# A change to a kernel

A Trainium2 kernel in raw Bass. Each change is traced through the code before it is run; then its result is given, and at the end why.

## The inputs

The reference program's inputs, by name, type and shape:

~~~text
x: float32 [50000, 128]
src: int32 [25000]
dst: int32 [25000]
edge_attr_64: float32 [25000, 64]
L0_gnn_W: float32 [128, 128]
L0_gnn_b: float32 [128]
L1_gnn_w1: float32 [320, 128]
L1_gnn_b1: float32 [128]
L1_gnn_w2: float32 [128, 128]
L1_gnn_b2: float32 [128]
L1_gnn_wg: float32 [320, 128]
L1_gnn_bg: float32 [128]
L1_gnn_wu: float32 [256, 128]
L1_gnn_bu: float32 [128]
~~~

## The kernel

This version passes the check below. Parts that the changes do not touch are left out, as marked.

~~~python
import numpy as np
import concourse.bass as bass
from concourse import mybir
from contextlib import ExitStack
F32, I32, F16, BF16 = mybir.dt.float32, mybir.dt.int32, mybir.dt.float16, mybir.dt.bfloat16
ALU, ACT = mybir.AluOpType, mybir.ActivationFunctionType
def gnn_kernel(nc, x, src, dst, edge_attr, W, b, w1, b1, w2, b2, wg, bg, wu, bu, out):
    P = 128
    N, D = x.shape
    E = src.shape[0]
    DE = edge_attr.shape[1]
    K = P - 2
    GT = 4
    T_REAL = -(-E // K)
    T = -(-T_REAL // (2 * GT)) * 2 * GT
    G = T // GT
    STEPS = G // 2
    R = 5
    RSTEPS = G // R
    assert RSTEPS * R == G
    SLOTS = T * P
    LAST_ROWS = E - (T_REAL - 1) * K
    NODE_GROUP = GT * P
    NG = -(-N // NODE_GROUP)
    NG_LAST_P = (N - (NG - 1) * NODE_GROUP) // GT
    PAIRS = NG // 2
    assert NG % 2 == 0 and 2 * STEPS == PAIRS + 1 and (N - (NG - 1) * NODE_GROUP) % GT == 0
    HI = -(-N // P)
    HC = -(-HI // P)
    NO_KEY = 65535.0
    SKIP = 70000.0
    FAR = 1.0e6
    EPS = 1e-5
    C1_TILES = T_REAL - P
    def dram(name, shape, dt):
        return nc.dram_tensor(name, shape, dt, kind="Internal").ap()
# ... lines 37 to 41 left out
    def slots_of(tab, g):
        return tab[bass.ds(g * (GT * P), GT * P), :].rearrange("(t s) d -> s t d", s=P)
    def nodes_of(tab, g, base=0, parts=P):
        return tab[bass.ds(g * NODE_GROUP + base, parts * GT), :].rearrange("(p j) d -> p (j d)", j=GT)
    ctx = ExitStack()
    with ctx:
        def sb(name, shape, dt=F32):
            return ctx.enter_context(nc.sbuf_tensor(name, shape, dt))
        def sem(name):
            return ctx.enter_context(nc.semaphore(name))
        bank = [ctx.enter_context(nc.psum_tensor(f"bank{i}", [P, 512], F32)) for i in range(8)]
        ident = sb("ident", [P, P])
        before = sb("before", [P, P])
# ... lines 55 to 71 left out
        plain_h = sb("plain_h", [P, D])
# ... lines 73 to 76 left out
        QK, QS, QD, QB, QF, QL = range(6)
# ... lines 78 to 104 left out
        s_consts, s_mask0, s_load, s_idx_ld, s_chain = (sem(n) for n in ("s_consts", "s_mask0", "s_load", "s_idx_ld", "s_chain"))
        s_prefill, s_pe0, s_act0 = (sem(n) for n in ("s_prefill", "s_pe0", "s_act0"))
# ... lines 107 to 114 left out
        def view(area, slots, *shape):
            lo = taken[area]
            taken[area] += slots
            assert taken[area] <= 38
            v_ = room[:, lo * GT * D:(lo + slots) * GT * D]
            if shape[0] == "rows":
                return v_.rearrange("p (u e) -> p u e", u=slots)
            if shape[0] == "tiles":
                return v_.rearrange("p (t d) -> p t d", d=D)
            return v_.rearrange("p (u t d) -> p u t d", u=slots, t=GT)
# ... lines 125 to 130 left out
        PT = 2 * GT
        ACT_TILES = 6
        nx, nz, nx1, nh, nz2, nout = ([view(0, 2, "tiles") for _ in range(2)] for _ in range(6))
# ... lines 134 to 136 left out
            def __init__(self, name, n):
                self.st = sb(name + "_st", [P, n, 6])
                self.tmp = sb(name + "_tmp", [P, 4, n])
                self.mean, self.var, self.mhalf, self.rstd = (sb(name + t, [P, n]) for t in ("_mean", "_var", "_mhalf", "_rstd"))
# ... lines 141 to 143 left out
        sN = {n: sem("n_" + n) for n in ("z1", "st1", "norm", "x1", "T", "Tev", "O", "h", "z2", "out", "out_v")}
        sN_x, sN_x1st, sN_outst = ([sem(f"n_{n}_{q}") for q in range(2)] for n in ("x", "x1st", "outst"))
# ... lines 146 to 150 left out
        AT = (0, 1, 0, 1, 2)
# ... lines 152 to 171 left out
        def steps(eng, body, count=STEPS):
            body(0)
            with eng.Fori(1, count - 1) as s:
                body(s)
            body(count - 1)
        assert STEPS % 2 == 1 and PAIRS == 2 * STEPS - 1
        HALF = STEPS // 2
        def steps_h(eng, body):
            body(0, 0, 0)
            body(1, 0, 1)
            body(2, 1, 0)
            with eng.Fori(1, HALF) as i:
                body(i * 2 + 1, i, 1)
                body(i * 2 + 2, i + 1, 0)
        def turns_a(j, q):
            return j - HALF - (1 - q)
        def steps_a(eng, body, start=0):
            for s in range(start, 5):
                body(s, (s + STEPS) // 2, (s + STEPS) % 2)
            with eng.Fori(2, HALF - 1) as i:
                body(i * 2 + 1, i + HALF + 1, 0)
                body(i * 2 + 2, i + HALF + 1, 1)
            body(STEPS - 2, 2 * HALF, 0)
            body(STEPS - 1, 2 * HALF, 1)
        def first(s):
            return isinstance(s, int) and s == 0
        def before_pair(k, n):
            return isinstance(k, int) and k < n
        def free(eng, semaphore, g, back):
            if not (isinstance(g, int) and g < back):
                eng.wait_ge(semaphore, g - back + 1)
        def back3(u):
            return next(d for d in range(1, R + 1) if AT[(u - d) % R] == AT[u])
        class Chain:
            def __init__(self, eng, semaphore, share=0):
                self.eng, self.semaphore, self.share, self.base, self.used = eng, semaphore, share, 0, 0
            def begin(self, s):
                self.base, self.used = s * self.share, 0
            def link(self, ins, beside=None, n=0):
                self.used += 1
                ins.then_inc(self.semaphore, 1)
                if beside is not None:
                    beside(n)
                self.eng.wait_ge(self.semaphore, self.base + self.used)
            def end(self):
                assert self.used <= self.share, self.used
                if self.used < self.share:
                    self.eng.sem_inc(self.semaphore, self.share - self.used)
        def inv_sqrt(chain, y, v_, mhalf, tmp, beside=None, n=0):
            nc.vector.tensor_scalar(mhalf, v_, -0.5, None, ALU.mult)
            chain.link(nc.vector.tensor_scalar(y.bitcast(I32), v_.bitcast(I32), -0.5, float(0x5F3759DF), ALU.mult, ALU.add), beside, n)
            for i in range(3):
                chain.link(nc.vector.tensor_tensor(tmp, y, y, ALU.mult), beside, n + 3 * i + 1)
                chain.link(nc.vector.tensor_tensor(tmp, tmp, mhalf, ALU.mult), beside, n + 3 * i + 2)
                chain.link(nc.vector.scalar_tensor_tensor(y, tmp, 1.5, y, ALU.add, ALU.mult), beside, n + 3 * i + 3)
        @block.vector
        def _(v):
# ... lines 229 to 258 left out
            nc.vector.tensor_tensor(rows[:, QB, :, 1:K], key[:, :, 1:K], key[:, :, 0:K - 1], ALU.not_equal)
            nc.vector.tensor_tensor(run_last[:, :, K - 1:K], key[:, :, K - 1:K], next_f[:, :].unsqueeze(2), ALU.not_equal)
            link(nc.vector.tensor_tensor(run_last[:, :, 0:K - 1], key[:, :, 0:K - 1], key[:, :, 1:K], ALU.not_equal))
            nc.vector.tensor_tensor(scan_in[:, :, :], rows[:, QB, :, 0:K], edge_f[:, :, :], ALU.mult)
            link(nc.vector.scalar_tensor_tensor(scan_in2[:, :, :], edge_f[:, :, :], 1.0 - FAR, run_last[:, :, :], ALU.add, ALU.mult))
            link(nc.vector.tensor_scalar(scan_in2[:, :, :], scan_in2[:, :, :], FAR, None, ALU.add))
            for c in range(2):
                nc.vector.tensor_tensor_scan(scan_lo[:, c, :], scan_in[:, c, :], scan_in[:, c, :], 0.0, ALU.max, ALU.max)
                nc.vector.tensor_tensor_scan(scan_hi[:, c, ::-1], scan_in2[:, c, ::-1], scan_in2[:, c, ::-1], FAR, ALU.min, ALU.min)
                nc.vector.tensor_scalar(rows[:, QF, c, 0:K], key[:, c, 0:K], key[:, c, 0:1], None, ALU.is_equal)
                nc.vector.tensor_scalar(rows[:, QL, c, 0:K], key[:, c, 0:K], key[:, c, K - 1:K], None, ALU.is_equal)
            nc.vector.tensor_tensor(tile_flags[:, :, 0:1], key[:, :, 0:1], prev_f[:, :].unsqueeze(2), ALU.is_equal)
            link(nc.vector.tensor_tensor(tile_flags[:, :, 1:2], key[:, :, 0:1], key[:, :, K - 1:K], ALU.is_equal))
            mark["scans"] = prep.used
# ... lines 273 to 286 left out
            for c in range(2):
                nc.vector.tensor_scalar(scan_lo[:, c, :], scan_lo[:, c, :], run_carry[:, 0, c:c + 1], None, ALU.max)
                ins = nc.vector.tensor_scalar(scan_hi[:, c, :], scan_hi[:, c, :], run_carry[:, 1, c:c + 1], None, ALU.min)
            link(ins)
            nc.vector.memset(rows[:, QD, :, K:P], 0.5)
# ... lines 292 to 300 left out
            nc.vector.tensor_copy(idx_src[:, :], cols[:, QS, :])
            nc.vector.tensor_scalar(hi_i[:, :], ckey, 0.5 - P / 2, 1.0 / P, ALU.add, ALU.mult)
            nc.vector.reciprocal(weight1[:, :], cols[:, QD, :])
            nc.vector.tensor_scalar(tmp_c[:, :], cols[:, QD, :], 1.0, None, ALU.max)
            link(nc.vector.tensor_scalar(valid[:, :], ckey, NO_KEY, None, ALU.is_lt))
            mark["deg"] = prep.used
            nc.vector.tensor_tensor(idx_dst[:, :], ckey, valid[:, :], ALU.mult)
            nc.vector.tensor_tensor(cols[:, QB, :], cols[:, QB, :], valid[:, :], ALU.mult)
            nc.vector.tensor_copy(hi_f[:, :], hi_i[:, :])
            link(nc.vector.scalar_tensor_tensor(weight1[:, :], weight1[:, :], 0.5, valid[:, :], ALU.mult, ALU.mult))
            link(nc.vector.scalar_tensor_tensor(lo_f[:, :], hi_f[:, :], -float(P), ckey, ALU.mult, ALU.add))
            link(nc.vector.scalar_tensor_tensor(cols[:, QB, :], ckey, -SKIP, cols[:, QB, :], ALU.add, ALU.mult))
            nc.vector.tensor_scalar(idx_out[:, :], cols[:, QB, :], SKIP, None, ALU.add)
            inv_sqrt(prep, rdst[:, :], tmp_c[:, :], half_c[:, :], scr_c[:, :])
            link(nc.vector.tensor_tensor(rdst[:, :], rdst[:, :], valid[:, :], ALU.mult))
            mark["idx"] = prep.used
            v.wait_ge(s_load, 16 * 16)
            link(nc.vector.tensor_copy(bias_part[:, :, :], bias_in[:, :, :]))
            nc.vector.tensor_scalar(bias3[:, :, :], bias_part[:, :, :], third_m[:, 0:1], None, ALU.mult)
            link(nc.vector.tensor_tensor(bias_rest[:, :, :], bias_in[:, :, :], bias_part[:, :, :], ALU.subtract))
            for n in (1, 2):
                link(nc.vector.tensor_copy(bias_part[:, :, :], bias_rest[:, :, :]))
                for w in range(4):
                    nc.vector.scalar_tensor_tensor(bias3[:, w, :], bias_part[:, w, :], third_m[:, n:n + 1], bias3[:, w, :], ALU.mult, ALU.add)
                link(nc.vector.tensor_tensor(bias_rest[:, :, :], bias_rest[:, :, :], bias_part[:, :, :], ALU.subtract))
            v.wait_ge(s_wt, 1)
            link(nc.vector.tensor_copy(WT[:, :], bank[6][:, 0:P]))
            mark["weights"] = prep.used
            v.wait_ge(s_act0, 1)
            def sums(nm, lo, hi, beside=lambda i: None):
                tmp, st = nm.tmp, nm.st
                nc.vector.tensor_tensor(tmp[:, 0, lo:hi], st[:, lo:hi, 1], st[:, lo:hi, 4], ALU.add)
                nc.vector.tensor_tensor(tmp[:, 1, lo:hi], st[:, lo:hi, 1], st[:, lo:hi, 4], ALU.subtract)
                chain.link(nc.vector.tensor_tensor(tmp[:, 2, lo:hi], st[:, lo:hi, 2], st[:, lo:hi, 5], ALU.add), beside, 0)
                nc.vector.tensor_scalar(nm.mean[:, lo:hi], tmp[:, 0, lo:hi], 0.5, None, ALU.mult)
                chain.link(nc.vector.scalar_tensor_tensor(tmp[:, 3, lo:hi], tmp[:, 1, lo:hi], D / 4.0, tmp[:, 1, lo:hi], ALU.mult, ALU.mult), beside, 1)
                chain.link(nc.vector.tensor_tensor(tmp[:, 3, lo:hi], tmp[:, 3, lo:hi], tmp[:, 2, lo:hi], ALU.add), beside, 2)
                chain.link(nc.vector.tensor_scalar(nm.var[:, lo:hi], tmp[:, 3, lo:hi], 1.0 / D, EPS, ALU.mult, ALU.add), beside, 3)
                inv_sqrt(chain, nm.rstd[:, lo:hi], nm.var[:, lo:hi], nm.mhalf[:, lo:hi], tmp[:, 0, lo:hi], beside, 4)
            def stats(nm, at, z, n):
                for t in range(n):
                    ins = nc.vector.bn_stats(nm.st[:, at + t, :], z[:, t, :])
                return ins
            def normalize(nm, at, dest, z, n):
                for t in range(n):
                    ins = nc.vector.tensor_scalar(dest[:, t, :], z[:, t, :], nm.mean[:, at + t:at + t + 1],
                                                  nm.rstd[:, at + t:at + t + 1], ALU.subtract, ALU.mult)
                return ins
            def first_sum(j, q):
                k = j * 2 + q
                v.wait_ge(sN_x[q], 32 * (j + 1))
                if not before_pair(k, 2):
                    v.wait_ge(sN["x1"], 2 * (k - 1))
                nc.vector.tensor_tensor(nz[q], nx[q], plain_h[:, :].unsqueeze(1).to_broadcast([P, PT, D]),
                                        ALU.add).then_inc(sN["z1"], 1)
            def first_stat(k, q, t):
                if t == 0:
                    v.wait_ge(sN["z1"], k + 1)
                ins = nc.vector.bn_stats(norm_n.st[:, t, :], nz[q][:, t, :])
                if t == PT - 1:
                    ins.then_inc(sN["st1"], 1)
            def nodes(j, q, here=True, ahead=True, beside=lambda i: None, shared=False):
                k = j * 2 + q
                there = not before_pair(k, 2)
                if there:
                    v.wait_ge(sN["h"], 2 * (k - 1))
                    if not before_pair(k, 4):
                        v.wait_ge(sN["out"], k - 3)
                    if shared and not before_pair(k, STEPS + 2):
                        v.wait_ge(sN["out_v"], k - 1 - STEPS)
                    nc.vector.tensor_tensor(nz2[q], nx1[q], nh[q], ALU.add).then_inc(sN["z2"], 1)
                    v.wait_ge(sN["z2"], k - 1)
                    chain.link(stats(norm_n, PT, nz2[q], PT))
                if here:
                    v.wait_ge(sN["st1"], k + 1)
                lo, hi = 0 if here else PT, 2 * PT if there else PT
                if not before_pair(k, 2):
                    v.wait_ge(sN["x1"], 2 * (k - 1))
                if not before_pair(k, 4):
                    v.wait_ge(sN["out"], k - 3)
                if shared and not before_pair(k, STEPS + 1):
                    v.wait_ge(sN["out_v"], k - STEPS)
                def beside_sums(i):
                    if ahead:
                        if i == 3:
                            first_sum(j + q, 1 - q)
                        if 5 <= i < 5 + PT:
                            first_stat(k + 1, 1 - q, i - 5)
                    beside(i)
                norm_n.rstd = rstd_n[q]
                sums(norm_n, lo, hi, beside_sums)
                nc.vector.scalar_tensor_tensor(shift_n[q][:, lo:hi], norm_n.mean[:, lo:hi], -1.0, norm_n.rstd[:, lo:hi],
                                               ALU.mult, ALU.mult).then_inc(sN["norm"], 1)
                if shared:
                    v.wait_ge(sN_outst[q], 32 * (j - 1))
                    normalize(norm_n, PT + ACT_TILES, nout[q][:, ACT_TILES:PT, :], nz2[q][:, ACT_TILES:PT, :],
                              PT - ACT_TILES).then_inc(sN["out_v"], 1)
            for u in range(R):
                nc.vector.tensor_copy(ids_b[:, u, :], idx_dst[:, u * GT:(u + 1) * GT]).then_inc(sB["ids"], 1)
            def hot(s, u, t):
                g = s * 2 + u
                if t == 0 and not first(s):
                    v.wait_ge(s_hot_used, g - 1)
                at = g * GT + t
                nc.vector.tensor_scalar(hot_lo[:, u, t, :], iota_h[:, 0:P], lo_f[:, bass.ds(at, 1)], None, ALU.is_equal)
                ins = nc.vector.tensor_scalar(hot_hi[:, u, t, :], iota_h[:, :], hi_f[:, bass.ds(at, 1)], None, ALU.is_equal)
                if t == GT - 1:
                    ins.then_inc(s_hot, 1)
            chain = Chain(v, sem("s_chain_h"), share=16)
            def step_h(s, j, q):
                def beside(i):
                    if 1 <= i <= 2 * GT:
                        hot(s, (i - 1) // GT, (i - 1) % GT)
                chain.begin(s)
                nodes(j, q, True, True, beside)
                chain.end()
            first_sum(0, 0)
            for t in range(PT):
                first_stat(0, 0, t)
            steps_h(v, step_h)
            chain = Chain(v, sem("s_chain_a"), share=18)
            def edge_weights(s, turn_, q):
                for u in range(2):
                    g = s * 2 + u
                    slot = 2 * q + u
                    v.wait_ge(sA_tab[slot], 64 * (turn_ + 1))
                    free(v, sA["part"], g, 4)
                    nc.vector.tensor_copy(idx_x1[:, bass.ds(g * GT, GT)], tabs[:, slot, :, 1])
                    nc.vector.tensor_tensor(weight0[0:K, bass.ds(g * GT, GT)], tabs[0:K, slot, :, 0],
                                            rdst[0:K, bass.ds(g * GT, GT)], ALU.mult).then_inc(sA["w"], 1)
                for u in range(2):
                    g = s * 2 + u
                    v.wait_ge(sA["w"], g + 1)
                    nc.vector.tensor_tensor(flw[:, 2 * q + u, :, :], firstlast[:, bass.ds(g * GT, GT), :],
                                            weight0[:, bass.ds(g * GT, GT)].unsqueeze(2).to_broadcast([P, GT, 2]),
                                            ALU.mult).then_inc(sA["flw"], 1)
            def step_a(s, j, q):
                chain.begin(s)
                end = isinstance(s, int)
                nodes(j, q, not (end and s == STEPS - 1), not (end and s >= STEPS - 2), shared=True)
                if not (end and s < 2):
                    edge_weights(s - 2, turns_a(j, q) - 1, q)
                chain.end()
            step_a(0, HALF, 1)
            v.wait_ge(s_pe0, 4)
            link(nc.vector.tensor_copy(tab[:, 0, :], bank[7][:, 0:HI]))
            mark["counts"] = prep.used
            nc.vector.tensor_scalar(tab[:, 4, :], tab[:, 0, :], 1.0, None, ALU.max)
            link(nc.vector.tensor_scalar(tab[:, 7, :], node_i[:, :], float(SLOTS), None, ALU.add))
            inv_sqrt(prep, tab[:, 5, :], tab[:, 4, :], tab[:, 8, :], tab[:, 6, :])
            v.wait_ge(s_pe0, 5)
            link(nc.vector.tensor_copy(tab[:, 1, :], bank[6][:, 0:HI]))
            link(nc.vector.tensor_tensor_scan(tab[:, 2, :], ones[:, 0:HI], tab[:, 1, :], 0.0, ALU.mult, ALU.add))
            link(nc.vector.tensor_tensor(tab[:, 3, :], tab[:, 2, :], tab[:, 1, :], ALU.subtract))
            link(nc.vector.tensor_tensor(tab[:, 3, :], tab[:, 3, :], bank[5][:, 0:HI], ALU.add))
            link(nc.vector.tensor_scalar(tab_i[:, :], tab[:, 3, :], 0.5 - K / 2, 1.0 / K, ALU.add, ALU.mult))
            link(nc.vector.tensor_copy(tab[:, 6, :], tab_i[:, :]))
            link(nc.vector.scalar_tensor_tensor(tab[:, 3, :], tab[:, 6, :], float(P - K), tab[:, 3, :], ALU.mult, ALU.add))
            link(nc.vector.tensor_tensor(tab[:, 6, :], tab[:, 3, :], tab[:, 7, :], ALU.subtract))
            link(nc.vector.scalar_tensor_tensor(tab[:, 6, :], tab[:, 0, :], 0.0, tab[:, 6, :], ALU.is_gt, ALU.mult))
            link(nc.vector.tensor_tensor(tab[:, 6, :], tab[:, 6, :], tab[:, 7, :], ALU.add))
            mark["tab"] = prep.used
            v.wait_ge(s_pe0, 6)
# ... lines 464 to 471 left out
            chain.begin(STEPS)
            nodes(STEPS, 0, False, False, shared=True)
            edge_weights(STEPS - 2, HALF - 1, 0)
            edge_weights(STEPS - 1, HALF, 1)
            def select(S, keys, weights, s, u, s_key, s_used, s_out):
                g = s * R + u
                v.wait_ge(s_key[u], 16 * (s + 1))
                free(v, s_used, g, R)
                for t in range(GT):
                    at = g * GT + t
                    ins = nc.vector.tensor_scalar(S[:, u, t, :], keys[:, u, t * P:(t + 1) * P], cols[:, QK, bass.ds(at, 1)],
                                                  weights[:, bass.ds(at, 1)], ALU.is_equal, ALU.mult)
                ins.then_inc(s_out, 1)
            def take_ids_b(s, u):
                nc.vector.tensor_copy(ids_b[:, u, :], idx_dst[:, bass.ds((s * R + u) * GT, GT)]).then_inc(sB["ids"], 1)
            def take_ids_d(s, u):
                nc.vector.tensor_copy(ids_d[:, u, :], idx_out[:, bass.ds((s * R + u) * GT, GT)]).then_inc(sD["ids"], 1)
            def edge_layer(begin, early, late, after_residual, before_norm, keys, S, weights, xd, h, z, dest, sem_of, s_key, s_xd, xd_count, s_st, st_count, s_done):
                def residual(s, u):
                    g = s * R + u
                    v.wait_ge(s_xd[u], xd_count * (s + 1))
                    v.wait_ge(sem_of["h"], g + 1)
                    free(v, s_done, g, R)
                    nc.vector.tensor_tensor(z[:, u, :, :], xd[:, u, :, :], h[:, u, :, :], ALU.add).then_inc(sem_of["z"], 1)
                    after_residual(s, u)
                def statistics(s, u):
                    v.wait_ge(sem_of["z"], s * R + u + 1)
                    return stats(norm_e, u * GT, z[:, u, :, :], GT)
                def norms(s, u, count):
                    for w in range(u, u + count):
                        if not (isinstance(s, int) and s == 0):
                            v.wait_ge(s_st[w], st_count * s)
                        before_norm(s, w)
                        normalize(norm_e, w * GT, dest[:, w, :, :], z[:, w, :, :], GT).then_inc(s_done, 1)
                def step(s, batches=((0, R),), ahead=True):
                    chain.begin(s)
                    behind = not first(s)
                    for u in range(R):
                        if ahead:
                            select(S, keys, weights, s, u, s_key, sem_of["A"], sem_of["S"])
                        if not behind:
# ... lines 513 to 548 left out
            def next_ids_b(s, u):
                if not (isinstance(s, int) and s == RSTEPS - 1):
                    take_ids_b(s + 1, u)
            edge_layer(False, ((0, R),), ((0, 3), (3, R - 3)), next_ids_b, lambda s, u: None, *layer_b)
            def product_c(g, u, n):
                v.wait_ge(sC["M"], g + 1)
                if n is not None:
                    v.wait_ge(sC_st[u], 16 * n)
                nc.vector.tensor_tensor(cm[:, u, :, :], bank[5][:, :].rearrange("p (t d) -> p t d", t=GT),
                                        bias_in[:, B_B2, :].unsqueeze(1).to_broadcast([P, GT, D]), ALU.add).then_inc(sC["mb"], 1)
                v.wait_ge(sC["mb"], g + 1)
                v.wait_ge(sC["g"], g + 1)
                nc.vector.scalar_tensor_tensor(cm[:, u, :, :], cg[:, u, :, :], 1.0, cm[:, u, :, :], ALU.add, ALU.mult).then_inc(sC["m"], 1)
            def step_c(s):
                for u in range(2):
# ... lines 564 to 588 left out
        def _(act):
            def turn():
                act.sem_inc(s_act_turn, 1)
            act.wait_ge(s_load, 16 * 16)
            nc.scalar.activation(plain_h[:, :], bias_in[:, B_B, :], ACT.Tanh).then_inc(s_act0, 1)
            def keep_part(g, u, s_part, s_partev, b0):
                act.wait_ge(s_part, g + 1)
                turn()
                nc.scalar.activation(part[:, :, bass.ds(g * GT, GT)].rearrange("p a t -> p t a"),
                                     bank[b0 + u][:, 0:2 * GT].rearrange("p (t a) -> p t a", a=2), ACT.Copy).then_inc(s_partev, 1)
            def nodes(j, q, here=True, shared=False):
                k = j * 2 + q
                act.wait_ge(sN["norm"], k + 1)
                if here:
                    if not before_pair(k, 2):
                        act.wait_ge(sN_x1st[q], 32 * j)
                    turn()
                    for t in range(PT):
                        ins = nc.scalar.activation(nx1[q][:, t, :], nz[q][:, t, :], ACT.Identity, bias=shift_n[q][:, t:t + 1],
                                                   scale=rstd_n[q][:, t:t + 1])
                        if t % GT == GT - 1:
                            ins.then_inc(sN["x1"], 1)
                def keep_turned(w):
                    act.wait_ge(sN["T"], 2 * k + w + 1)
                    if not before_pair(k, 2):
                        act.wait_ge(sN["O"], 2 * k + w - 3)
                    nc.scalar.activation(nx1T[q][:, w, :], bank[w][:, :], ACT.Copy).then_inc(sN["Tev"], 1)
                def second_norm(lo, hi):
                    for t in range(lo, hi):
                        ins = nc.scalar.activation(nout[q][:, t, :], nz2[q][:, t, :], ACT.Identity,
                                                   bias=shift_n[q][:, PT + t:PT + t + 1], scale=rstd_n[q][:, PT + t:PT + t + 1])
                    return ins
                there = not before_pair(k, 2)
                if here:
                    keep_turned(0)
                if there:
                    if not before_pair(k, 4):
                        act.wait_ge(sN_outst[q], 32 * (j - 1))
                    turn()
                    second_norm(0, GT)
                if here:
                    keep_turned(1)
                if there:
                    second_norm(GT, ACT_TILES if shared else PT).then_inc(sN["out"], 1)
                if here:
                    if there:
                        act.wait_ge(sN["z2"], k - 1)
                    for w in range(2):
                        act.wait_ge(sN["O"], 2 * k + w + 1)
                        nc.scalar.activation(nh[q][:, w * GT:(w + 1) * GT, :].rearrange("p t d -> p (t d)"), bank[2 + w][:, :],
                                             ACT.Silu).then_inc(sN["h"], 1)
            steps_h(act, lambda s, j, q: nodes(j, q))
            def step_a(s, j, q):
                nodes(j, q, not (isinstance(s, int) and s == STEPS - 1), True)
                for u in range(2):
                    if not (isinstance(s, int) and s < 3):
                        keep_part(s * 2 - 6 + u, u, sA["part"], sA["partev"], 4)
# ... lines 646 to 649 left out
            def tanh_b(g, u):
                act.wait_ge(sB["O"], g + 1)
                free(act, sB["z"], g, R)
                nc.scalar.activation(bh[:, u, :, :].rearrange("p t d -> p (t d)"), bank[3 + AT[u]][:, :], ACT.Tanh).then_inc(sB["h"], 1)
            def step_b(s):
                for u in range(R):
                    g = s * R + u
                    act.wait_ge(sB["A"], g + 1)
                    free(act, sB["O"], g, back3(u))
                    nc.scalar.activation(baT[:, AT[u], :], bank[AT[u]][:, :], ACT.Copy).then_inc(sB["Aev"], 1)
                    if not (first(s) and u == 0):
                        tanh_b(g - 1, (u - 1) % R)
# ... lines 662 to 666 left out
            def gates_c(g, u):
                early = isinstance(g, int) and g < 2
                act.wait_ge(sC["H"], g + 1)
                if not early:
                    act.wait_ge(sC["M"], g - 1)
                nc.scalar.activation(chT[:, u, :], bank[3][:, :], ACT.Silu, bias=b1c[:, 0:1]).then_inc(sC["h"], 1)
                act.wait_ge(sC["G"], g + 1)
                if not early:
                    act.wait_ge(sC["m"], g - 1)
                nc.scalar.activation(cg[:, u, :, :].rearrange("p t d -> p (t d)"), bank[4][:, :], ACT.Tanh, scale=0.5).then_inc(sC["g"], 1)
            def step_c(s):
                for u in range(2):
                    g = s * 2 + u
                    act.wait_ge(sC["T"], g + 1)
                    if not first(s):
                        act.wait_ge(sC["G"], g - 1)
                    nc.scalar.activation(csT[:, u, :], bank[0][:, :], ACT.Copy).then_inc(sC["sT"], 1)
                    nc.scalar.activation(ceT[0:DE, u, :], bank[2][0:DE, :], ACT.Copy).then_inc(sC["eT"], 1)
                    if not (first(s) and u == 0):
                        gates_c(g - 1, 1 - u)
                    if not first(s):
                        keep_part(g - 2, u, sC["part"], sC["partev"], 6)
# ... lines 689 to 695 left out
            def silu_d(g, u):
                act.wait_ge(sD["O"], g + 1)
                free(act, sD["z"], g, R)
                nc.scalar.activation(dh[:, u, :, :].rearrange("p t d -> p (t d)"), bank[6 + u % 2][:, :], ACT.Silu).then_inc(sD["h"], 1)
            def step_d(s):
                for u in range(R):
                    g = s * R + u
                    free(act, sD["O"], g, back3(u))
                    act.wait_ge(sD["T"], g + 1)
                    nc.scalar.activation(dxT[:, AT[u], :], bank[3 + AT[u]][:, :], ACT.Copy).then_inc(sD["Tev"], 1)
                    act.wait_ge(sD["A"], g + 1)
                    nc.scalar.activation(daT[:, AT[u], :], bank[AT[u]][:, :], ACT.Copy).then_inc(sD["Aev"], 1)
                    if not (first(s) and u == 0):
                        silu_d(g - 1, (u - 1) % R)
# ... lines 710 to 715 left out
        def _(pe):
            mm = nc.tensor.matmul
            def transpose(dest, src_, parts=P):
                return nc.tensor.transpose(dest, src_, ident[0:parts, 0:parts])
# ... lines 720 to 729 left out
            for a in range(2):
                for c in range(2):
                    transpose(bank[2][:, 2 * a + c:2 * a + c + 1], line_ex[0:1, a, c * P:(c + 1) * P], 1)
            mm(bank[3][:, :], ones[0:1, 0:P], line[0:1, 2:4, :].rearrange("o a b -> o (a b)"), start=True, stop=True).then_inc(s_pe0, 1)
            pe.wait_ge(s_chain, mark["rows"])
            for n in range(6):
# ... lines 736 to 740 left out
            def bias_mm(dest, n):
                return mm(dest, onesb[:, :], bias3[:, n, :].unsqueeze(1).to_broadcast([P, GT, D]), start=True, stop=False)
            def tile_at(t):
                return slice(t * P, (t + 1) * P)
            def nodes(j, q):
                k = j * 2 + q
                for w in range(2):
                    pe.wait_ge(sN["x1"], 2 * k + w + 1)
                    if not before_pair(k, 1):
                        pe.wait_ge(sN["Tev"], 2 * k + w - 1)
                    for t in range(GT):
                        ins = transpose(bank[w][:, tile_at(t)], nx1[q][:, w * GT + t, :])
                    ins.then_inc(sN["T"], 1)
                for w in range(2):
                    pe.wait_ge(sN["Tev"], 2 * k + w + 1)
                    if not before_pair(k, 1):
                        pe.wait_ge(sN["h"], 2 * k + w - 1)
                    bias_mm(bank[2 + w][:, :], B_BU)
                    for t in range(GT):
                        ins = mm(bank[2 + w][:, tile_at(t)], nx1T[q][:, w, tile_at(t)], wux[:, :], start=False, stop=t == GT - 1)
                    ins.then_inc(sN["O"], 1)
            def step_h(s, j, q):
                for u in range(2):
                    pe.wait_ge(s_hot, s * 2 + u + 1)
                    for t in range(GT):
                        ins = mm(bank[7][:, 0:HI], hot_lo[0:K, u, t, :], hot_hi[0:K, u, t, :], start=False, stop=False)
                    ins.then_inc(s_hot_used, 1)
                nodes(j, q)
            steps_h(pe, step_h)
            mm(bank[7][:, 0:HI], zerosb[:, 0:P], zerosb[:, 0:HI], start=False, stop=True).then_inc(s_pe0, 1)
            pe.wait_ge(s_chain, mark["counts"])
            mm(bank[5][:, 0:HI], before[:, :], tab[:, 0, :], start=True, stop=True)
            mm(bank[6][:, 0:HI], ones[:, 0:P], tab[:, 0, :], start=True, stop=True).then_inc(s_pe0, 1)
            pe.wait_ge(s_chain, mark["tab"])
            for c in range(HC):
# ... lines 776 to 780 left out
            def parts_a(s, turn_, q):
                for u in range(2):
                    g = s * 2 + u
                    slot = 2 * q + u
                    pe.wait_ge(sA_xs[slot], 16 * (turn_ + 1))
                    pe.wait_ge(sA["flw"], g + 1)
                    if not first(s):
                        pe.wait_ge(sA["partev"], g - 1)
                    for t in range(GT):
                        ins = mm(bank[4 + u][:, 2 * t:2 * t + 2], axs[:, slot, t, :], flw[:, slot, t, :], start=t == 0, stop=t == GT - 1)
                    ins.then_inc(sA["part"], 1)
            def step_a(s, j, q):
                if not (isinstance(s, int) and s < 3):
                    parts_a(s - 3, turns_a(j, 1 - q) - (1 if q else 2), 1 - q)
                if not (isinstance(s, int) and s == STEPS - 1):
                    nodes(j, q)
# ... lines 797 to 800 left out
            def carry_mm(s_cpe):
                pe.wait_ge(s_cpe, 1)
                for a in range(2):
                    for c in range(2):
                        ins = transpose(bank[6][:, (2 * a + c) * P:(2 * a + c + 1) * P], carry[:, a, c * P:(c + 1) * P])
                ins.then_inc(s_cpe, 1)
            carry_mm(s_cpe0)
            def out_b(g, u):
                pe.wait_ge(sB["Aev"], g + 1)
                free(pe, sB["h"], g, back3(u))
                o = bank[3 + AT[u]]
                bias_mm(o[:, :], B_B)
                for t in range(GT):
                    ins = mm(o[:, tile_at(t)], baT[:, AT[u], tile_at(t)], WT[:, :], start=False, stop=t == GT - 1)
                ins.then_inc(sB["O"], 1)
            def step_b(s):
                for u in range(R):
                    g = s * R + u
                    pe.wait_ge(sB_xs[u], 16 * (s + 1))
                    pe.wait_ge(sB["S"], g + 1)
                    free(pe, sB["Aev"], g, back3(u))
                    for t in range(GT):
                        ins = mm(bank[AT[u]][:, tile_at(t)], bxs[:, u, t, :], bS[:, u, t, :], start=t == 0, stop=t == GT - 1)
                    ins.then_inc(sB["A"], 1)
                    if not (first(s) and u == 0):
                        out_b(g - 1, (u - 1) % R)
# ... lines 827 to 849 left out
            def part_c(g, u):
                pe.wait_ge(sC["m"], g + 1)
                pe.wait_ge(sC["cfl"], g + 1)
                if not (isinstance(g, int) and g < 2):
                    pe.wait_ge(sC["partev"], g - 1)
                for t in range(GT):
                    ins = mm(bank[6 + u][:, 2 * t:2 * t + 2], cm[:, u, t, :], cfl[:, u, t, :], start=t == 0, stop=t == GT - 1)
                ins.then_inc(sC["part"], 1)
            def messages_c(g, u):
# ... lines 859 to 864 left out
                mm(bank[3][:, :], w1d[:, :], cdT[:, u, :], start=False, stop=False)
                mm(bank[3][:, :], w1e[:, :], ceT[0:DE, u, :], start=False, stop=True).then_inc(sC["H"], 1)
                if later:
                    pe.wait_ge(sC["g"], g)
# ... lines 869 to 880 left out
            def step_c(s):
                for u in range(2):
                    g = s * 2 + u
                    transposes_c(s, u)
                    if not (first(s) and u == 0):
                        messages_c(g - 1, 1 - u)
# ... lines 887 to 895 left out
            def out_d(g, u):
                pe.wait_ge(sD["Tev"], g + 1)
                pe.wait_ge(sD["Aev"], g + 1)
                free(pe, sD["h"], g, 2 if u else 1)
                o = bank[6 + u % 2]
                bias_mm(o[:, :], B_BU)
                for t in range(GT):
                    mm(o[:, tile_at(t)], dxT[:, AT[u], tile_at(t)], wux[:, :], start=False, stop=False)
                    ins = mm(o[:, tile_at(t)], daT[:, AT[u], tile_at(t)], wua[:, :], start=False, stop=t == GT - 1)
                ins.then_inc(sD["O"], 1)
# ... lines 906 to 927 left out
        def _(sp):
# ... lines 929 to 935 left out
            with nc.allow_non_contiguous_dma(reason="one key per tile"):
                pairs = ((prev_i[1:P, 0:1], K - 1, P - 1), (prev_i[0:C1_TILES, 1:2], P * K - 1, C1_TILES),
                         (next_i[:, 0:1], K, P), (next_i[0:C1_TILES - 1, 1:2], (P + 1) * K, C1_TILES - 1))
                for tile, at, n in pairs:
                    sp.dma_start(tile, dst[at:at + (n - 1) * K + 1].unsqueeze(1)[::K, :]).then_inc(s_idx_ld, 16)
            sp.wait_ge(s_prefill, 2)
            for tile, ap in ((Wsb[:, :], W), (w1s[:, :], w1[0:D, :]), (w1d[:, :], w1[D:2 * D, :]), (w1e[:, :], w1[2 * D:, :]),
# ... lines 943 to 946 left out
            for n, ap in ((B_B, b), (B_B2, b2), (B_BG, bg), (B_BU, bu)):
                sp.dma_start(bias_in[:, n, :], ap.unsqueeze(0).to_broadcast([P, D])).then_inc(s_load, 16)
            sp.wait_ge(s_chain, mark["keys"])
            sp.dma_start(key_rows[0:P, :], rows[:, QK, 0, :]).then_inc(s_keys, 16)
            sp.dma_start(key_rows[P:T, :], rows[0:T - P, QK, 1, :]).then_inc(s_keys, 16)
            def load_nodes(j, q):
                for w in range(2):
                    g = (j * 2 + q) * 2 + w
                    parts = NG_LAST_P if isinstance(g, int) and g == NG - 1 else P
                    sp.dma_start(nx[q][0:parts, w * GT:(w + 1) * GT, :].rearrange("p j d -> p (j d)"),
                                 nodes_of(x, g, 0, parts)).then_inc(sN_x[q], 16)
            def store_nodes(j, q, tile, table, base, s_done, groups=(0, 1)):
                for w in groups:
                    g = (j * 2 + q) * 2 + w
                    parts = NG_LAST_P if isinstance(g, int) and g == NG - 1 else P
                    sp.dma_start(nodes_of(table, g, base, parts),
                                 tile[0:parts, w * GT:(w + 1) * GT, :].rearrange("p j d -> p (j d)")).then_inc(s_done, 16)
            def nodes(j, q, here=True, ahead=True, shared=False):
                k = j * 2 + q
                if ahead:
                    sp.wait_ge(sN["z1"], k + 1)
                    load_nodes(j + 1, q)
                if here:
                    sp.wait_ge(sN["x1"], 2 * (k + 1))
                    store_nodes(j, q, nx1[q], x1_tab, SLOTS, sN_x1st[q])
                if not before_pair(k, 2):
                    sp.wait_ge(sN["out"], k - 1)
                    store_nodes(j - 1, q, nout[q], out, 0, sN_outst[q], (0,))
                    if shared:
                        sp.wait_ge(sN["out_v"], k + 1 - STEPS)
                    store_nodes(j - 1, q, nout[q], out, 0, sN_outst[q], (1,))
            load_nodes(0, 0)
            load_nodes(0, 1)
            def step_h(s, j, q):
                for u in range(2):
                    slot = 2 * q + u
                    sp.wait_ge(sH_xs[slot], 64 * (j + 1))
                    sp.dma_start(slots_of(src_feat, s * 2 + u), xs[:, slot, :, :]).then_inc(sH_st[slot], 16)
                nodes(j, q)
# ... lines 986 to 995 left out
            def load_a(s, u, slot):
                free(sp, sA["part"], s * 2 + u, 4)
                sp.dma_start(axs[:, slot, :, :], slots_of(src_feat, s * 2 + u)).then_inc(sA_xs[slot], 16)
            def step_a(s, j, q):
                end = isinstance(s, int)
                if not (end and s < 1):
                    for u in range(2):
                        load_a(s - 1, u, 2 * (1 - q) + u)
                nodes(j, q, not (end and s == STEPS - 1), not (end and s >= STEPS - 3), True)
# ... lines 1005 to 1016 left out
            def load_keys_b(s, u):
                g = s * R + u
                free(sp, sB["S"], g, R)
                sp.dma_start(bkey[:, u, :], key_rows[bass.ds(g * GT, GT), :].rearrange("t s -> (t s)").unsqueeze(0)
                             .to_broadcast([P, GT * P])).then_inc(sB_key[u], 16)
            sp.wait_ge(s_keys, 32)
            for u in range(R):
# ... lines 1024 to 1030 left out
            def load_b(s, u):
                g = s * R + u
                if not first(s):
                    load_keys_b(s, u)
                free(sp, sB["A"], g, R)
                sp.dma_start(bxs[:, u, :, :], slots_of(src_feat, g)).then_inc(sB_xs[u], 16)
            def store_b(s, u):
                g = s * R + u
                sp.wait_ge(sB["x1"], g + 1)
                sp.dma_start(slots_of(x1_tab, g), bx1[:, u, :, :]).then_inc(sB_st[u], 16)
            def step_b(s):
                if not (isinstance(s, int) and s == RSTEPS - 1):
                    for u in range(R):
                        load_b(s + 1, u)
                if not first(s):
                    for u in range(R):
                        store_b(s - 1, u)
# ... lines 1048 to 1068 left out
            def store_c(g, u):
                sp.wait_ge(sC["m"], g + 1)
                sp.dma_start(slots_of(messages, g), cm[:, u, :, :]).then_inc(sC_st[u], 16)
            def step_c(s):
                for u in range(2):
                    if not (isinstance(s, int) and s == STEPS - 1):
                        load_c(s + 1, u)
                    if not (first(s) and u == 0):
                        store_c(s * 2 + u - 1, 1 - u)
            for u in range(2):
                load_c(0, u)
            def load_keys_d(s, u):
                g = s * R + u
                free(sp, sD["S"], g, R)
                sp.dma_start(dkey[:, u, :], key_rows[bass.ds(g * GT, GT), :].rearrange("t s -> (t s)").unsqueeze(0)
                             .to_broadcast([P, GT * P])).then_inc(sD_key[u], 16)
            def load_residual_d(s, u):
                g = s * R + u
                free(sp, sD["z"], g, R)
                sp.dma_start(dxd[:, u, :, :], slots_of(x1_tab, g)).then_inc(sD_xd[u], 16)
# ... lines 1089 to 1104 left out
            sp.wait_ge(s_cst1, 64)
            def load_d(s, u):
                g = s * R + u
                if not first(s):
                    load_keys_d(s, u)
                free(sp, sD["A"], g, R)
                sp.dma_start(dms[:, u, :, :], slots_of(messages, g)).then_inc(sD_ms[u], 16)
            for u in range(R):
                load_d(0, u)
            def step_d(s):
                for u in range(R):
                    load_d(s + 1, u)
                for u in range(R):
                    load_residual_d(s + 1, u)
            step_d(0)
            with sp.Fori(1, RSTEPS - 1) as s:
                step_d(s)
            for u in range(R):
                sp.wait_ge(sD_st[u], 64 * RSTEPS)
        @block.gpsimd
        def _(pool):
            nc.gpsimd.iota(iota_i[:, :], pattern=[[1, HI]], base=0, channel_multiplier=0)
            nc.gpsimd.iota(node_i[:, :], pattern=[[P, HI]], base=0, channel_multiplier=1)
            nc.gpsimd.iota(edge_i[:, :, :], pattern=[[P * K, 2], [1, K]], base=0, channel_multiplier=K)
            nc.gpsimd.memset(ones[:, :], 1.0).then_inc(s_mask0, 1)
            pool.wait_ge(s_mask0, 1)
            nc.gpsimd.affine_select(out=ident[:, :], in_=ones[:, 0:P], pattern=[[-1, P]], compare_op=ALU.is_equal,
                                    fill=0.0, base=0, channel_multiplier=1)
            nc.gpsimd.affine_select(out=third_m[:, :], in_=ones[:, 0:3], pattern=[[-1, 3]], compare_op=ALU.is_equal,
                                    fill=0.0, base=0, channel_multiplier=1)
            nc.gpsimd.affine_select(out=before[:, :], in_=ones[:, 0:P], pattern=[[1, P]], compare_op=ALU.is_gt,
                                    fill=0.0, base=0, channel_multiplier=-1).then_inc(s_consts, 1)
            def turn():
                pool.sem_inc(s_pool_turn, 1)
            def take_ids(ids, idx, s, u, s_ids, slot=None):
                g = s * 2 + u
                nc.gpsimd.tensor_copy(ids[:, u if slot is None else slot, :], idx[:, bass.ds(g * GT, GT)]).then_inc(s_ids, 1)
                pool.wait_ge(s_ids, g + 1)
                turn()
            def gather(dest, table, ids, u, t, s_done):
                nc.gpsimd.indirect_dma_start(dest, None, table, bass.IndirectOffsetOnAxis(ap=ids[:, u, t:t + 1], axis=0)
                                             ).then_inc(s_done, 16)
            pool.wait_ge(s_chain, mark["deg"])
            def step_h(s, j, q):
                for u in range(2):
                    slot = 2 * q + u
                    if not before_pair(s, 2):
                        pool.wait_ge(sH_st[slot], 16 * j)
                        turn()
                    take_ids(ids_h, idx_src, s, u, s_hids, slot)
                    for t in range(GT):
                        gather(xs[:, slot, t, :], x[:, :], ids_h, slot, t, sH_xs[slot])
            steps_h(pool, step_h)
            pool.wait_ge(s_tab, 32)
            def step_a(s, j, q):
                for u in range(2):
                    slot = 2 * q + u
                    if not before_pair(s, 2):
                        pool.wait_ge(sA["flw"], s * 2 + u - 3)
                        turn()
                    take_ids(ids_a, idx_src, s, u, sA["ids"], slot)
                    for t in range(GT):
                        gather(tabs[:, slot, t, :], node_tab[:, :], ids_a, slot, t, sA_tab[slot])
            steps_a(pool, step_a)
            for q in range(2):
                for u in range(2):
                    pool.wait_ge(sH_st[2 * q + u], 16 * (HALF + 1 - q))
            def step_b(s):
                for u in range(R):
                    if not first(s):
                        pool.wait_ge(sB["z"], s * R + u - R + 1)
                        turn()
                    pool.wait_ge(sB["ids"], s * R + u + 1)
                    turn()
                    for t in range(GT):
                        gather(bxd[:, u, t, :], x[:, :], ids_b, u, t, sB_xd[u])
            steps(pool, step_b, RSTEPS)
            for u in range(R):
                pool.wait_ge(sB_st[u], 16 * RSTEPS)
            for q in range(2):
                pool.wait_ge(sN_x1st[q], 32 * (STEPS - q))
            def step_c(s):
                for u in range(2):
                    if not first(s):
                        pool.wait_ge(sC["T"], s * 2 + u - 1)
                        turn()
                    take_ids(ids_c, idx_x1, s, u, sC["ids"])
                    for t in range(GT):
                        gather(cxs[:, u, t, :], x1_tab[:, :], ids_c, u, t, sC_xs[u])
            steps(pool, step_c)
            for q in range(2):
                pool.wait_ge(sN_outst[q], 32 * (STEPS - q))
            def step_d(s):
                for u in range(R):
                    pool.wait_ge(sD["ids"], s * R + u + 1)
                    turn()
                    pool.wait_ge(sD["out"], s * R + u + 1)
                    turn()
                    for t in range(GT):
                        nc.gpsimd.indirect_dma_start(out[:, :], bass.IndirectOffsetOnAxis(ap=ids_d[:, u, t:t + 1], axis=0),
                                                     dout[:, u, t, :], None, bounds_check=N - 1, oob_is_err=False
                                                     ).then_inc(sD_st[u], 16)
            steps(pool, step_d, RSTEPS)
_INS = ["x", "src", "dst", "edge_attr_64", "L0_gnn_W", "L0_gnn_b", "L1_gnn_w1", "L1_gnn_b1", "L1_gnn_w2", "L1_gnn_b2",
        "L1_gnn_wg", "L1_gnn_bg", "L1_gnn_wu", "L1_gnn_bu"]
def kernel(**inputs):
    import concourse.bacc as _bacc
    from concourse.bass_utils import run_bass_kernel_spmd as _run
    nc = _bacc.Bacc("TRN2", target_bir_lowering=False, num_devices=1)
    arrays, args = {}, []
    for name in _INS:
        a = np.ascontiguousarray(inputs[name])
        arrays[f"in_{name}_dram"] = a
        args.append(nc.dram_tensor(f"in_{name}_dram", a.shape, mybir.dt.from_np(a.dtype), kind="ExternalInput").ap())
    shape = inputs["x"].shape
    args.append(nc.dram_tensor("out_dram", shape, F32, kind="ExternalOutput").ap())
# ... lines 1221 to 1224 left out
~~~

## The check

Each version is built for the chip and then run in the instruction-level simulator with its race detector on. The run must end, and the outputs must be finite and agree with the reference within bounds. A version can fail by a data race, a semaphore race, a deadlock, NaN or inf, wrong values, a read of memory that it has not written, or a refusal by the build. The simulator fills memory that was never written with NaN and refuses most reads of bytes that still belong to an earlier tile.

## Change 1, to the kernel above

~~~diff
--- before.py
+++ after.py
@@ -359,7 +359,7 @@
                 ins = nc.vector.bn_stats(norm_n.st[:, t, :], nz[q][:, t, :])
                 if t == PT - 1:
                     ins.then_inc(sN["st1"], 1)
-            def nodes(j, q, here=True, ahead=True, beside=lambda i: None, shared=False):
+            def nodes(j, q, here=True, ahead=True, beside=lambda i: None, shared=False, adds=True):
                 k = j * 2 + q
                 there = not before_pair(k, 2)
                 if there:
@@ -382,7 +382,7 @@
                     v.wait_ge(sN["out_v"], k - STEPS)
                 def beside_sums(i):
                     if ahead:
-                        if i == 3:
+                        if i == 3 and adds:
                             first_sum(j + q, 1 - q)
                         if 5 <= i < 5 + PT:
                             first_stat(k + 1, 1 - q, i - 5)
@@ -412,7 +412,7 @@
                     if 1 <= i <= 2 * GT:
                         hot(s, (i - 1) // GT, (i - 1) % GT)
                 chain.begin(s)
-                nodes(j, q, True, True, beside)
+                nodes(j, q, True, True, beside, adds=False)
                 chain.end()
             first_sum(0, 0)
             for t in range(PT):
@@ -1154,6 +1154,13 @@
                     take_ids(ids_h, idx_src, s, u, s_hids, slot)
                     for t in range(GT):
                         gather(xs[:, slot, t, :], x[:, :], ids_h, slot, t, sH_xs[slot])
+                    if u == 0:
+                        pool.wait_ge(sN_x[1 - q], 32 * (j + q + 1))
+                        if not before_pair(s, 1):
+                            pool.wait_ge(sN["x1"], 2 * s)
+                        turn()
+                        nc.gpsimd.tensor_tensor(nz[1 - q], nx[1 - q], plain_h[:, :].unsqueeze(1).to_broadcast([P, PT, D]),
+                                                ALU.add).then_inc(sN["z1"], 1)
             steps_h(pool, step_h)
             pool.wait_ge(s_tab, 32)
             def step_a(s, j, q):
~~~

### Trace

1. The diff in order.
 - Hunk 1: the Vector helper `nodes` gains the parameter `adds=True`.
 - Hunk 2: in `beside_sums`, `first_sum(j + q, 1 - q)` runs only with `adds`. `first_stat` stays. This touches `nz`, `nx`, `plain_h`, `sN["z1"]`, `sN["x1"]` and `sN_x`.
 - Hunk 3: `step_h` passes `adds=False`. The phase-A calls keep the default.
 - Hunk 4: the Pool's `step_h`, after the gathers of `u == 0`, waits on `sN_x[1 - q]` and, past step 0, on `sN["x1"]`. It then bumps its turn and adds `nx[1 - q]` and `plain_h` into `nz[1 - q]`, with an increment of `sN["z1"]`.

2. Hunks 1 to 3: is every pair still summed exactly once? Pair 0 comes from the retained `first_sum(0, 0)` on Vector. Pool step s makes pair s + 1: step 0 makes pair 1 in slot 1, step 1 (j=0, q=1) makes pair 2 in slot 0, and step STEPS-1 makes pair STEPS. `step_a(0, HALF, 1)` has k = 2*HALF + 1 = STEPS, so Vector finds that pair made, and its own call, with `adds` true, makes pair STEPS + 1. The count is complete with no repeat.

3. Which waits went with the removed call? `first_sum(j + q, 1 - q)` had `v.wait_ge(sN_x[q], 32 * (j + 1))` with the arguments substituted, so 32*(j + q + 1) on slot 1-q. The Pool has that same value: step 0 waits for 32 on slot 1, step 1 waits for 64 on slot 0, step 2 (j=1, q=0) waits for 64 on slot 1. Each pair brings two DMAs of 16, so the counts agree.

4. Buffer reuse: can the Pool overwrite `nz[1 - q]` while pair s - 1 is still read? The old guard for pair k' = s + 1 was `sN["x1"]` at 2*(k' - 1) = 2*s, skipped for k' < 2. The new wait is 2*s, skipped for s = 0. At s=1 it waits for 2, both halves of pair 0. ACT reads `nz[0]` before those increments, and pair 0's statistics precede `sN["norm"]`, which ACT waited on. In a middle step s=10 it waits for 20, pairs 0 to 9, so the slot of pair 9 is free. That suspicion ends there.

5. Is the operation legal on the Pool? Operands are fp32, and `nz`, `nx`, `plain_h` are SBUF views, one a broadcast read. PSUM, which GpSimd cannot access, is not involved. The shape [P, PT, D] is the one used before. Sharing ports with Vector delays an instruction but orders nothing and corrupts nothing.

6. Could the new waits make a cycle? Pool at s waits for `x1` of pair s-1. Vector's pair s-1 needs `hot`, the statistics of pair s from an earlier Pool add (made at Pool step s-1), and node loads. The store of pair s-1's gathered rows waits on `sH_xs`, whose gathers were issued earlier. The Pool's `u == 1` gathers come after the add, and SP at step s waits on `sH_xs` of both slots before its `nodes`. What the Pool waits for at s is the load of pair s+1: SP issues it in step s-1, after `z1` reaches s, which does not need the Pool's step s. The dependence goes backwards in step number, so no cycle shows.

7. Who writes `plain_h` before the Pool's first read? Only ACT: `nc.scalar.activation(plain_h[:, :], bias_in[:, B_B, :], ACT.Tanh).then_inc(s_act0, 1)`, after `act.wait_ge(s_load, 16 * 16)`. Vector guards its own reads by `v.wait_ge(s_act0, 1)`, which stands after `mark["weights"]`. Does the Pool have a path to that? Its waits up to the first add are `s_mask0`, `s_chain` at `mark["deg"]`, `s_hids`, and `sN_x[1]` at 32. `mark["deg"]` is reached by Vector before `mark["idx"]`, before `s_load` and before `s_act0`, so it carries no knowledge of the Tanh. `sN_x[1]` is incremented by SP's `load_nodes(0, 1)`, and the printed SP lines before it wait on `s_prefill` and `s_chain` at `mark["keys"]`, neither produced by the Tanh. For s = 0 the `x1` wait is skipped. So the first Pool read of `plain_h` is unordered against ACT's write. In time the Tanh may well have finished, since the bias DMAs are issued before the node loads, but DMA issue order is not completion order, and no semaphore says so.

8. Could hidden lines close it? The unseen lines of the other engines cannot be settled, but no printed edge goes from ACT's Tanh to the Pool at step 0. From step 1 on, `x1` from ACT does cover `plain_h`; only the first add is exposed.

9. Second suspicion: `sN["z1"]` now has two producers. Vector increments it for pair 0, the Pool for pair 1, and the Pool's first add waits for nothing Vector does after `deg`. Vector meanwhile still has `idx`, the bias work and the weights before `first_sum(0, 0)`. The Pool can bring `z1` to 1 first. Then `first_stat(0, 0, 0)` waits for k + 1 = 1 and SP's `nodes(0, 0)` waits for 1 before reloading `nx[0]`, and both can be met by the Pool's increment while pair 0's sum is unfinished. The statistics of `nz[0]` would lose their ordering too, and the reload would run against Vector's read. This is a semaphore race as well as more data races. From s = 1 on, the `x1` wait puts the Pool's increment behind the earlier sums.

10. Weighing: two faults belong to step 0. The missing order from the Tanh to the Pool's read of `plain_h` exists on every schedule and is met when the add accesses memory, before its own increment of `z1` can confuse any wait. The `z1` ambiguity follows from the same instruction's completion. The forecast is a data race on `plain_h` first, with a semaphore race on `z1` the next likeliest report.

Verdict before the run: it fails with a data race (chance of passing: 4 in 100).

### Result

The version failed with a data race.

~~~text
RaceCondition: Single-core race (core 0)
READ(plain_h) without proper synchronization with prior op WRITE(plain_h) which is Activation instruction #1, but this READ is only synchronized with Activation instructions through #0.
Prior Instruction I-3371 : ACT Activation wait:S[s_load]>=256 out=[dt.float32@plain_h_set:[[128, 128], [1, 128]]] in=[dt.float32@bias_in_set:[[512, 128], [1, 128]], 0, 1, 0] func=ActivationFunctionType.Tanh  update:S[s_act0]++1
Current Instruction I-7103 :  PL TensorTensor out=[dt.float32@room_set+5120:[[19456, 128], [1, 1024]]] in=[dt.float32@room_set+3072:[[19456, 128], [1, 1024]], dt.float32@plain_h_set:[[128, 128], [0, 8], [1, 128]]] op=AluOpType.add  update:S[n_z1]++1
~~~

## Trying a fix

Step 7 found this fault: READ(plain_h) by I-7103 on the Pool is synchronized with Activation only through #0, while the Tanh I-3371 is #1. Step 9 adds n_z1's unordered producers. One step-0 wait for Vector's first z1 increment, itself behind s_act0, supplies both orders.

~~~diff
--- before.py
+++ after.py
@@ -1157,5 +1157,7 @@
                     if u == 0:
                         pool.wait_ge(sN_x[1 - q], 32 * (j + q + 1))
-                        if not before_pair(s, 1):
+                        if before_pair(s, 1):
+                            pool.wait_ge(sN["z1"], 1)
+                        else:
                             pool.wait_ge(sN["x1"], 2 * s)
                         turn()
~~~

Vector passes `v.wait_ge(s_act0, 1)` before `first_sum(0, 0)`, so its increment carries the Tanh's write and makes z1 count pair 0 first. Later Pool increments follow in order, and Vector's phase-A sum follows st1. The Pool now waits on weights and node load 0, neither needing its gathers by the printed lines. A left-out dependence or a register limit remains a small risk; a pass is expected. Chance of passing: 85 in 100.

The patched version passed the check.

The run confirms that the step-0 wait on `sN["z1"]` orders the Tanh before the Pool's first sum; nothing was run on a chip. The patch cures the fault and keeps the moved sums. That sum and the Pool's step-0 gathers of `u == 1` give up overlap with Vector's weight setup and pair 0's sum. No run showed the second fault of step 9 alone. A Pool wait on `s_act0` alone would leave that fault in place.

## Why change 1 failed

The rule is from the Trainium skill's architecture overview: engines run in parallel and synchronise only through semaphores. Before the change every `first_sum` call ran on Vector, behind `v.wait_ge(s_act0, 1)`, in the program order of one engine. For a second producer, an increment that a wait did not count is safe when it is ordered after the wait, or after the increments that the wait counted.

A chip would be exposed too: if the Tanh is late, the sum takes old bytes. How often this would happen was not measured.

The trace in hindsight. The forecast was right. Step 7 decided it, and step 8 narrowed the exposure to step 0, which fits the message. Step 8 mentions left-out Vector lines, but the verdict does not rest on them, and the message settles that no hidden wait supplied the order. The second fault, of step 9, was not reported, as the run stopped on `plain_h` first; in the patched version the same wait puts pair 0's increment before the Pool's first one. The cycle doubt of step 6 was not settled by the failure; the patched version, which keeps those waits, ran to its end.

To carry over. When an operation moves to another engine, list every operand and find what orders the new engine after each writer on another engine, directly or through a chain of waits, including one-time setup waits that stood far above the old call. Also check every wait on the semaphore it increments: an increment from the new engine that such a wait does not count is safe when it is ordered after that wait or after the increments it counts.
